# Patch embedding, windowed and anchored linear attention, top-2 expert feed-forward

A Trainium2 kernel in raw Bass, and a series of changes to it. Each change is traced through the code, then its result is given.

The kernel embeds 16 images as 608 tokens, handled as six groups of up to 114 tokens, and runs attention as a software pipeline of GROUPS + 5 = 11 steps. At each step the tensor, vector and scalar queues work on different groups, while the gpsimd queue runs group by group; they hand results over through counting semaphores, with SBUF tensors of two to four slots indexed by the group number. The eight PSUM banks are reused by many stages, and each reuse by real work is ordered, directly or through other waits, after the bank's last reader. Router logits then pick two experts per token, rows are scattered to per-expert tiles in DRAM, and an expert loop over 17 tiles adds weighted answers into `sums`. Filler matmuls on `ones` keep the tensor engine busy between real work; they carry no semaphore.

## The inputs

The reference program's inputs, by name, type and shape:

~~~text
x: float32 [16, 3, 96, 96]
cls_tok: float32 [1, 1, 192]
L0_tok_W_emb: float32 [768, 192]
L0_tok_b_emb: float32 [192]
L0_tok_pos_embedding: float32 [1, 37, 192]
L0_tok_cls_token: float32 [1, 1, 192]
L0_attn_qkv_w: float32 [576, 192]
L0_attn_out_w: float32 [192, 192]
L0_attn_anchor_q: float32 [1, 12, 192]
L0_attn_w_local: float32 []
L0_attn_w_stride: float32 []
L0_attn_w_global: float32 []
L0_ffn_Wg: float32 [192, 8]
L0_ffn_W1: float32 [8, 192, 768]
L0_ffn_b1: float32 [8, 768]
L0_ffn_W2: float32 [8, 768, 192]
L0_ffn_b2: float32 [8, 192]
~~~

## The kernel

This version passes the check below. Parts that the changes do not touch are left out, as marked.

~~~python
from contextlib import ExitStack
import numpy as np
import concourse.bass as bass
from concourse import mybir
F32 = mybir.dt.float32
F32R = mybir.dt.float32r
I32 = mybir.dt.int32
U32 = mybir.dt.uint32
ALU = mybir.AluOpType
ACT = mybir.ActivationFunctionType
AX = mybir.AxisListType
IMAGES = 16
CH, SIDE, PATCH = 3, 96, 16
GRID = SIDE // PATCH
D = 192
SEQ = GRID * GRID + 2
TOK = IMAGES * SEQ
PER = 3
GTOK = PER * SEQ
GROUPS = -(-IMAGES // PER)
HALF = D // 2
HEADS, HD = 12, 16
HH = HEADS // 2
ANCH = 12
HA = HH * ANCH
TW = 2 * HD
PAIRS = HALF // TW
KV = 2 * PER * TW
WIN, STRIDE = 12, 3
KS = 4
KCH = CH * PATCH * PATCH // 128
E, DF = 8, 768
FCH = DF // 128
TOP = 2
SLOTS = 128
REGION = -(-TOK // SLOTS)
EXTRA = (TOP * TOK - 1) // SLOTS
TILES = E + EXTRA
EMPTY = E * REGION
PASS = DF // 2
AHEAD = 4
WARM = 30
HEAD = 128
TAIL = D - HEAD
WIDE = D + TAIL
ROW = WIDE + 2
DIRECT = GROUPS - 3
REPEATS = ((0, 1, 2), (3, 4, 5), (6, 7))
BIAS_LO = 96
END = BIAS_LO + 1
NS = 6
FILL = (
    (0, 0, 0, 0, 0, 0, 0),
    (0, 0, 0, 0, 0, 0, 0),
    (2, 0, 0, 0, 0, 0, 0),
    (0, 0, 3, 1, 2, 0, 0),
    (0, 0, 0, 0, 0, 0, 0),
    (0, 0, 0, 0, 0, 0, 0),
    (0, 0, 1, 0, 0, 2, 2),
    (1, 1, 1, 1, 1, 1, 1),
    (2, 2, 2, 2, 2, 1, 1),
    (2, 0, 1, 0, 0, 2, 1),
    (2, 0, 2, 2, 0, 1, 1),
)
TAIL_FILL = (3, 2, 6, 8)
EPS_LN = 1e-5
EPS_DEN = 1e-6
ROWS = IMAGES * GRID
def group(g):
    n = min(PER, IMAGES - PER * g)
    return g * GTOK, n * SEQ, n
CONSTS = {
    "ident": (128, 128),
    "band": (GTOK + 1, GTOK),
    "blk": (HALF, HALF),
    "ablk": (HA, HALF),
    "parity": (HALF, 2),
# ... lines 78 to 90 left out
OFF = {}
# ... lines 92 to 95 left out
CONST_COLS = _at
# ... lines 97 to 129 left out
def build(nc, x, cls_tok, w_emb, b_emb, pos_emb, cls0, qkv_w, out_w, anchor_q, w_loc, w_str, w_glo,
          wg, w1, b1, w2, b2, consts, out):
    sent = nc.dram_tensor("sent", (EMPTY + 1, SLOTS, ROW), F32).ap()
    sums = nc.dram_tensor("sums", (TOK + SLOTS, D), F32).ap()
    halves = nc.dram_tensor("halves", (2, E, DF), F32).ap()
    with ExitStack() as ctx:
        def pool(stack):
            def sb(name, shape, dt=F32):
                return stack.enter_context(nc.sbuf_tensor(name, shape, dt))
            return sb
        def sem(name):
            return ctx.enter_context(nc.semaphore(name))
        psum = ctx.enter_context(nc.psum_tensor("ps", [128, 8, 512], F32))
# ... lines 143 to 348 left out
        ac_weights = sem("ac_weights")
        ac_anchor_sum = sem("ac_anchor_sum")
        ac_xhat_turned = sem("ac_xhat_turned")
        ac_exp = sem("ac_exp")
        ac_v = sem("ac_v")
        ac_keys_turned = sem("ac_keys_turned")
        ac_local_queries = sem("ac_local_queries")
        ac_strided_queries = sem("ac_strided_queries")
# ... lines 357 to 366 left out
        ac_answers = sem("ac_answers")
        gp = sem("gp")
        gp_anchors = sem("gp_anchors")
        gp_ktok_one = sem("gp_ktok_one")
        gp_blank = sem("gp_blank")
        gp_own = sem("gp_own")
        gp_route_zero = sem("gp_route_zero")
        gp_bias_split = sem("gp_bias_split")
        gp_vexp_zero = sem("gp_vexp_zero")
        gp_masked_values = sem("gp_masked_values")
        gp_head_values = sem("gp_head_values")
        gp_row = sem("gp_row")
        block = ctx.enter_context(nc.Block())
        def patches_of(wh, k):
            return xT[:, k, :].rearrange("p (b s) -> p b s", s=SEQ)[:, :, 2:SEQ].rearrange(
                "p b (i w) -> p w i b", w=GRID)[:, 3 * wh:3 * wh + 3]
        def patch_rows(c, wh):
            return xr[:, 3 * wh:3 * wh + 3, c * PATCH:(c + 1) * PATCH, :]
        def image_rows(c, wh):
            return ximg[:, c, :, 3 * PATCH * wh:3 * PATCH * (wh + 1)].rearrange("p y (w x) -> p w y x", x=PATCH)
        def load_rows(engine, c, i):
            engine.dma_start(ximg[i * IMAGES:(i + 1) * IMAGES, c].rearrange("p y w -> p (y w)"),
                             x.rearrange("b c (i y) w -> c i b (y w)", y=PATCH)[c, i]).then_inc(x_in[c], 16)
        def turned(u):
            return ps[u % 4][:, 0:3 * ROWS].rearrange("p (w i b) -> p w i b", w=3, b=IMAGES)
        def xhat_bank(g):
            return ps[7] if g >= 4 else ps[g % 2]
        def halves_of(bank, n):
            return bank.rearrange("p (i t) -> p i t", i=2)[:, :, 0:n]
        w1lo = w1s[:].bitcast(F32R)
        def patches_over(engine):
            engine.wait_ge(pe_patch_turned, 2 * KCH)
        def turning_over(engine):
            engine.wait_ge(pe_weights_turned, 6)
            engine.wait_ge(pe_base, 1)
        def embedding_over(engine):
            engine.wait_ge(pe_embedded, GROUPS)
        def attention_over(engine):
            engine.wait_ge(pe_heads, GROUPS)
        @block.sync
        def _(sp):
# ... lines 408 to 427 left out
            for e in range(0, E, 2):
                sp.dma_start(w1s[:, e:e + 2, 0], w1[e:e + 2, 0:HEAD].rearrange("e p f -> p e f")).then_inc(w1_in, 16)
                sp.dma_start(w1s[0:TAIL, e:e + 2, 1], w1[e:e + 2, HEAD:D].rearrange("e p f -> p e f")).then_inc(w1_in, 16)
            sp.wait_ge(gp_blank, 1)
            sp.dma_start(sent.rearrange("r p c -> p r c"),
                         blank[:].unsqueeze(1).broadcast_to([SLOTS, EMPTY + 1, ROW])).then_inc(sent_blank, 16)
            sp.dma_start(sums[TOK:], blank[:, 0:D]).then_inc(sums_in, 16)
            def load_w2(e):
                sp.dma_start(w2s[:, e], w2[e].rearrange("(k p) c -> p k c", p=128)).then_inc(w2_in if e < AHEAD else w2_late, 16)
            for e in range(AHEAD):
                load_w2(e)
# ... lines 439 to 477 left out
                sp.wait_ge(added, 16 * (j - NS + 1))
                load_tile(j)
            sp.wait_ge(added, 16 * TILES)
            flat = out.rearrange("b s d -> (b s) d")
            sp.dma_start(flat.rearrange("(q r) c -> q (r c)", q=IMAGES),
                         sums[0:TOK].rearrange("(q r) c -> q (r c)", q=IMAGES)).then_inc(out_done, 16)
            sp.wait_ge(out_done, 16)
        @block.tensor
        def _(pe):
            def hold_clock(bank, count):
                for _ in range(count):
                    pe.matmul(bank[:, 0:128], ones[:, 0:128], ones[:, 0:128], start=True, stop=True)
            def hold_aside(count, bank=ps[7]):
                for _ in range(count):
                    pe.matmul(bank[96:128, 0:256], ones[:, 0:32], ones[:], start=True, stop=True)
            pe.wait_ge(dv_one, 1)
            hold_clock(ps[4], WARM)
            pe.wait_ge(ident_in, 16)
            def turn_patches(k):
                for wh in range(2):
                    u = 2 * k + wh
                    if wh:
                        pe.wait_ge(ac_patch_rows, k // 2 + 1)
                    else:
                        pe.wait_ge(dv_patch_rows, k // 2 + 1)
                    if u >= 4:
                        pe.wait_ge(ac_patches if wh else dv_patches, k - 1)
                    for w in range(3):
                        last = pe.transpose(ps[u % 4][:, w * ROWS:(w + 1) * ROWS],
# ... lines 507 to 564 left out
            def embed(g):
                pe.wait_ge(dv_embedded, g - 1)
                for k in range(KCH):
                    embed_part(g, k)
            def xhat_turn(g):
                t0, n, _ = group(g)
                pe.wait_ge(ac_xhat, g + 1)
                if g >= 4:
                    pe.wait_ge(dv_embedded, GROUPS)
                    pe.wait_ge(ac_xhat_turned, g)
                elif g >= 2:
                    pe.wait_ge(ac_xhat_turned, g - 1)
                for i in range(2):
                    last = pe.transpose(xhat_bank(g)[0:HALF, i * GTOK:i * GTOK + n],
                                        xn[0:n, g, i * HALF:(i + 1) * HALF], ident[0:n, 0:n])
                last.then_inc(pe_xhat_turned, 1)
# ... lines 581 to 584 left out
            def project_qkv(g):
# ... lines 586 to 592 left out
                elif g == 1:
                    pe.wait_ge(dv_features, 1)
                if g >= 1:
                    pe.wait_ge(ac_keys_turned, g)
                for i in range(2):
                    k = HALF + 1 - i
# ... lines 599 to 605 left out
            def project_out(g):
                t0, n, _ = group(g)
                pe.wait_ge(ac_heads, g + 1)
                pe.wait_ge(ac_from_anchors, min(g + 2, GROUPS))
                for i in range(2):
                    last = pe.matmul(ps[0][0:n, 0:D], oT[:, g % 2, i, 0:n], woT[:, i, :], start=(i == 0), stop=(i == 1))
                last.then_inc(pe_projected, 1)
            def outputs(g, i):
                t0, n, imgs = group(g)
                w = n
                pe.wait_ge(dv_keys_values, g + 1)
                pe.wait_ge(dv_windows, 2 * g + 2)
                pe.wait_ge(gp_head_values, 2 * (g + 1))
                pe.wait_ge(ac_from_anchors, g + 1)
                if g >= 1:
                    pe.wait_ge(ac_heads, g)
                else:
                    pe.wait_ge(ac_xhat_turned, GROUPS)
                for a in range(2):
                    for r in range(PAIRS):
                        hh = i * HH + 2 * r + a
                        pe.matmul(ps[7][TW * r:TW * (r + 1), i * GTOK:i * GTOK + w], vexp[0:n, g % 2, hh, :],
                                  at[0:n, g % 2, hh, 0:w], start=(a == 0), stop=False, skip_group_check=True)
                for kind in range(2):
                    for b in range(imgs):
                        cols = slice(b * SEQ, (b + 1) * SEQ)
                        for r in range(PAIRS):
                            rows = slice(TW * r, TW * (r + 1))
                            last = pe.matmul(ps[7][rows, i * GTOK + b * SEQ:i * GTOK + (b + 1) * SEQ],
                                             kvb[rows, g % 2, i, kind * PER + b, :], qx[rows, g % 2, kind, i, cols],
                                             start=False, stop=(kind == 1 and b == imgs - 1), skip_group_check=True)
                if i == 1:
                    last.then_inc(pe_heads, 1)
            def key_sums(g):
                t0, n, _ = group(g)
                pe.wait_ge(dv_features, g + 1)
                if g >= 1:
                    pe.wait_ge(dv_key_sums, g)
                else:
                    pe.wait_ge(ac_weights, 6)
                if g >= 3:
                    pe.wait_ge(dv_windows, 2 * (g - 2))
                pe.matmul(ps[4][0:n, 0:D], band[:, 0:n], ktok[:, g % KS, :], start=True, stop=True)
                pe.matmul(ps[4][0:n, D:2 * D], strided[0:n, 0:n], ktok[0:n, g % KS, :], start=True, stop=True).then_inc(pe_key_sums, 1)
            def turn_keys(g):
                t0, n, imgs = group(g)
                pe.wait_ge(ac_v, g + 1)
                for i in range(2):
                    keys = ktok[0:n, g % KS, i * HALF:(i + 1) * HALF]
                    c = i * (GTOK + PER)
                    pe.transpose(ps[3][0:HALF, c:c + n], keys, ident[0:n, 0:n])
                    last = pe.matmul(ps[3][0:HALF, c + n:c + n + imgs], keys, vmask[0:n, PER:PER + imgs], start=True, stop=True)
                last.then_inc(pe_keys_turned, 1)
            def turn_queries(g):
                t0, n, imgs = group(g)
                pe.wait_ge(dv_queries, g + 1)
                pe.wait_ge(dv_features, min(g + 2, GROUPS))
                for kind in range(2):
                    for i in range(2):
# ... lines 665 to 676 left out
            def through_anchors(g):
                t0, n, imgs = group(g)
                pe.wait_ge(ac_global_queries, g + 1)
                pe.wait_ge(ac_keys_turned, g + 1)
                if g == 0:
                    pe.wait_ge(ac_xhat_turned, 3)
                if g >= 1:
                    pe.wait_ge(ac_from_anchors, g)
                if g >= 2:
                    pe.wait_ge(dv_h2, g - 1)
                for i in range(2):
                    pe.matmul(ps[0][0:HA, i * GTOK:i * GTOK + n], aq[:, i, :], qgT[:, g % 2, i, 0:n],
                              start=True, stop=True)
                for i in range(2):
                    last = pe.matmul(ps[0][0:HA, 256 + i * PER:256 + i * PER + imgs], aq[:, i, :], kT[:, g % 3, i, n:n + imgs],
                                     start=True, stop=True)
                last.then_inc(pe_on_anchors, 1)
            def keys_values(g):
                n = group(g)[1]
                pe.wait_ge(gp_masked_values, 2 * (g + 1))
                if g >= 1:
                    pe.wait_ge(dv_windows, 2 * g)
                for i in range(2):
                    for r in range(PAIRS):
                        c = i * HALF + r * TW
                        last = pe.matmul(ps[5][TW * r:TW * (r + 1), i * KV:(i + 1) * KV], ktok[0:n, g % KS, c:c + TW],
                                         vm[0:n, g % 2, i, r].rearrange("p k c -> p (k c)"), start=True, stop=True)
                last.then_inc(pe_keys_values, 1)
            def scores(g, i):
                t0, n, _ = group(g)
                if i == 0:
                    pe.wait_ge(ac_keys_turned, g + 1)
                    pe.wait_ge(ac_local_queries, g + 1)
                    pe.wait_ge(dv_keys_values, g + 1)
                    pe.wait_ge(dv_key_sums, min(g + 3, GROUPS))
                    if g >= 4:
                        pe.wait_ge(dv_places, g - 3)
                    if g == 0:
                        pe.wait_ge(dv_embedded, GROUPS)
                else:
                    pe.wait_ge(dv_windows, 2 * g + 1)
                for r in range(PAIRS):
                    rows = slice(TW * r, TW * (r + 1))
                    last = pe.matmul(psum[0:n, 4 + r, 0:2 * n], kT[rows, g % 3, i, 0:n], qlb[rows, g % 2, i, :, 0:n],
                                     start=True, stop=True)
                last.then_inc(pe_scores, 1)
            def from_anchors(g):
                t0, n, _ = group(g)
                pe.wait_ge(dv_anchored, g + 1)
                for i in range(2):
                    last = pe.matmul(ps[0][0:HALF, i * GTOK:i * GTOK + n], aqT[:, i].rearrange("p h d -> p (h d)"),
                                     qas[:, g % 2, i, 0:n], start=True, stop=True)
                last.then_inc(pe_from_anchors, 1)
            def x2_turn(g):
                t0, n, _ = group(g)
                pe.wait_ge(ac_x2, g + 1)
                pe.wait_ge(ac_global_queries, min(g + 4, GROUPS))
                if g >= 1:
                    pe.wait_ge(dv_logits, g)
                for i in range(2):
                    last = pe.transpose(ps[1][0:HALF, i * GTOK:i * GTOK + n],
                                        row[0:n, g, 0, i * HALF:(i + 1) * HALF], ident[0:n, 0:n])
                last.then_inc(pe_x2_turned, 1)
            def logits(g):
                t0, n, _ = group(g)
                pe.wait_ge(ac_x2_turned, g + 1)
                for i in range(2):
                    last = pe.matmul(ps[1][0:n, 256:256 + E], x2T[:, g % 2, i, 0:n], wgs[:, i, :],
                                     start=(i == 0), stop=(i == 1))
                last.then_inc(pe_logits, 1)
            def places(g):
                t0, n, _ = group(g)
                pe.wait_ge(dv_both, 2 * g + 1)
                pe.wait_ge(dv_windows, 2 * min(g + 4, GROUPS))
                if g >= 1:
                    pe.wait_ge(dv_places, g)
                pe.matmul(ps[4][0:n, 0:E], before[0:n, 0:n], both[0:n, g, :], start=True, stop=False)
                pe.matmul(ps[4][0:n, 0:E], ones[0:GTOK, 0:n], run[:, g, :], start=False, stop=True).then_inc(pe_places, 1)
            def turn_combine(gs):
                pe.wait_ge(dv_combine, gs[-1] + 1)
                if gs[0] == 0:
                    pe.wait_ge(dv_windows, 2 * GROUPS)
                else:
                    pe.wait_ge(ac_combine_turned, 1)
                for g in gs:
                    n = group(g)[1]
                    last = pe.transpose(ps[5][0:E, (g - gs[0]) * GTOK:(g - gs[0]) * GTOK + n], comb[0:n, g, :], ident[0:n, 0:n])
                last.then_inc(pe_combine_turned, 1)
            def output_biases(gs):
                pe.wait_ge(ac_combine_turned, 1 if gs[0] == 0 else 2)
                if gs[0] == 0:
                    pe.wait_ge(dv_windows, 2 * GROUPS)
                    pe.wait_ge(ac_heads, GROUPS)
                else:
                    pe.wait_ge(dv_places, GROUPS)
                for g in gs:
                    t0, n, _ = group(g)
                    pe.matmul(ps[(6, 7, 4)[g // 2]][0:n, (g % 2) * 256:(g % 2) * 256 + D], cT[:, t0:t0 + n], b2s[:],
                              start=True, stop=True).then_inc(pe_out_bias, 1)
            for t in range(GROUPS + 5):
                if t == 2:
                    pe.wait_ge(dv_embedded, 4)
                if t == 3:
                    pe.wait_ge(wg_in, 32)
                if 0 <= t - 3 < GROUPS:
                    through_anchors(t - 3)
                    keys_values(t - 3)
                hold_aside(FILL[t][0])
                if 0 <= t - 1 < GROUPS:
                    key_sums(t - 1)
                    turn_keys(t - 1)
                if 1 <= t < 4:
                    xhat_turn(t + 1)
                hold_aside(FILL[t][1])
                if 0 <= t - 4 < GROUPS:
                    outputs(t - 4, 0)
                if t == GROUPS + 3:
                    hold_aside(1)
                    x2_turn(GROUPS - 2)
                    hold_aside(2)
                    places(GROUPS - 3)
                hold_aside(FILL[t][2])
                if 0 <= t - 3 < GROUPS:
                    scores(t - 3, 0)
                if 0 <= t - 2 < GROUPS:
                    turn_queries(t - 2)
                if t == 3:
                    xhat_turn(5)
                if 0 <= t - 4 < GROUPS:
                    outputs(t - 4, 1)
                hold_aside(FILL[t][3])
                if 0 <= t - 3 < GROUPS:
                    from_anchors(t - 3)
                if t - 5 == GROUPS - 1 or 0 <= t - 5 < GROUPS - 2:
                    x2_turn(t - 5)
                hold_aside(FILL[t][4])
                if 0 <= t - 3 < GROUPS:
                    scores(t - 3, 1)
                hold_aside(FILL[t][5])
                if 0 <= t - 5 < GROUPS:
                    logits(t - 5)
                if t == GROUPS + 3:
                    hold_aside(1)
                if 0 <= t - 6 < GROUPS - 3:
                    places(t - 6)
                hold_aside(FILL[t][6])
                if 0 <= t - 4 < GROUPS:
                    project_out(t - 4)
                if t == GROUPS + 3:
                    hold_aside(1)
                    places(GROUPS - 2)
                    turn_combine(range(4))
                if 1 <= t < GROUPS - 3:
                    embed(t + 3)
                if t < GROUPS:
                    project_qkv(t)
                if t == 0:
                    turn_anchors()
                    xhat_turn(1)
                    embed(2)
                    embed(3)
            hold_aside(TAIL_FILL[0])
            places(GROUPS - 1)
            pe.wait_ge(dv_both, 2 * GROUPS)
            pe.matmul(ps[0][0:1, 0:E], ones[0:GTOK, 0:1], run[:, GROUPS, :], start=True, stop=True).then_inc(pe_counts, 1)
            output_biases(range(4))
            hold_aside(TAIL_FILL[1], ps[3])
            turn_combine(range(4, GROUPS))
            hold_aside(TAIL_FILL[2], ps[3])
            output_biases(range(4, GROUPS))
            hold_aside(TAIL_FILL[3], ps[3])
            def turn_tokens(j):
                pe.wait_ge(xs_in[j % NS], 16 * (j // NS + 1))
                if j >= 2:
                    pe.wait_ge(dv_x_low, j - 1)
                pe.transpose(ps[j % 2][:, 0:SLOTS], xs[:, j % NS, 0:HEAD], ident)
                pe.transpose(ps[j % 2][:, SLOTS:2 * SLOTS],
                             xs[:, j % NS, HEAD:WIDE],
                             ident).then_inc(pe_tile_turned, 1)
            def of_expert(weights, expert):
                return weights[:, bass.ds(expert, 1)].rearrange("p e f -> p (e f)")
            def hidden(j, expert):
                pe.wait_ge(ac_x_high, j + 1)
                pe.wait_ge(dv_x_low, j + 1)
                for c in range(2):
                    if j >= 1:
                        pe.wait_ge(dv_hidden if c else ac_hidden, j)
                    cols = slice(c * PASS, (c + 1) * PASS)
                    products = ((xhi[:, j % 2, 0, :], w1hi[:, :, 0, cols]),
# ... lines 866 to 873 left out
            def turn_hidden(j):
# ... lines 875 to 877 left out
                for c in range(2):
                    pe.wait_ge(dv_hidden if c else ac_hidden, j + 1)
                    for k in range(3):
                        last = pe.transpose(ps[4 + c][:, k * 128:(k + 1) * 128],
# ... lines 882 to 926 left out
        def _(ve):
            links = [0]
            def link(ins):
                links[0] += 1
                ins.then_inc(dv, 1)
                ve.wait_ge(dv, links[0])
            ve.memset(ones[:], 1.0).then_inc(dv_one, 1)
            ve.memset(posb[0:1, :], 0.0).then_inc(dv_posb_zero, 1)
            ve.memset(xT[:].rearrange("p k (b s) -> p k b s", s=SEQ)[:, :, :, 0:2], 0.0).then_inc(dv_class_zero, 1)
# ... lines 936 to 957 left out
            def blend():
                ve.wait_ge(ac_band_exp, 1)
                link(ve.tensor_reduce(wv[:, 3:4], wv[:, 0:3], AX.X, ALU.add))
                link(ve.reciprocal(wvn[:, 3:4], wv[:, 3:4]))
                link(ve.tensor_scalar(wvn[:, 0:3], wv[:, 0:3], wvn[:, 3:4], None, ALU.mult))
            def blend_masks():
                ve.tensor_scalar(bandw[:], band[0:GTOK, :], wvn[:, 0:1], None, ALU.mult)
                for kind in range(2):
                    link(ve.tensor_scalar(pairw[:, kind * PER:(kind + 1) * PER, :],
                                          const("pair").unsqueeze(1).broadcast_to([HALF, PER, TW]),
                                          wvn[0:HALF, kind + 1:kind + 2], None, ALU.mult))
            def moments(g, n, src):
                link(ve.bn_stats(stats[0:n, g, :], src))
                ve.bn_aggr(mv[0:n, g, :], stats[0:n, g, :]).then_inc(dv_moments, 1)
            ve.wait_ge(ac_base, 1)
            def embedded(g):
                n = group(g)[1]
                ve.wait_ge(pe_embedded, g + 1)
                ve.tensor_tensor(h[0:n, g, :], ps[6 + g % 2][0:n, 0:D], hbase[0:n, :], ALU.add).then_inc(dv_embedded, 1)
                ve.wait_ge(dv_embedded, g + 1)
                moments(g, n, h[0:n, g, :])
            embedded(0)
            embedded(1)
            blend_from_largest()
            def features(g):
                t0, n, _ = group(g)
                src = ps[2][0:n, 0:2 * D]
                ve.wait_ge(pe_qk, g + 1)
                ve.wait_ge(ac_exp, g + 1)
                if g >= KS:
                    ve.wait_ge(pe_keys_values, g - KS + 1)
                ve.scalar_tensor_tensor(qktok[0:n, g % KS, :], src, 1.0, qkexp[0:n, :], ALU.max, ALU.min).then_inc(dv_features, 1)
            def scaled_queries(g):
                t0, n, _ = group(g)
                ve.tensor_tensor(prod[0:n, 2, :], qtok[0:n, g % KS, :], aqs[0:n, :], ALU.mult).then_inc(dv, 1)
                links[0] += 1
                ve.wait_ge(pe_key_sums, g + 1)
                ve.tensor_tensor(prod[0:n, 0:2, :], ps[4][0:n, 0:2 * D].rearrange("p (a c) -> p a c", a=2),
                                 qtok[0:n, g % KS, :].unsqueeze(1).broadcast_to([n, 2, D]), ALU.mult).then_inc(dv_key_sums, 1)
                ve.wait_ge(dv, links[0])
                ve.wait_ge(dv_key_sums, g + 1)
                link(ve.tensor_reduce(den[0:n], prod[0:n].rearrange("p a (h d) -> p a h d", d=HD), AX.X, ALU.add))
                link(ve.tensor_scalar(den[0:n], den[0:n], EPS_DEN, None, ALU.max))
                link(ve.reciprocal(den[0:n], den[0:n]))
                if g >= 2:
                    ve.wait_ge(pe_queries_turned, 2 * (g - 1))
                ve.tensor_tensor(qsc[0:n, g % 2].rearrange("p a (h d) -> p a h d", d=HD),
                                 qtok[0:n, g % KS, :].rearrange("p (h d) -> p h d", d=HD).unsqueeze(1).broadcast_to([n, 3, HEADS, HD]),
                                 den[0:n].unsqueeze(3).broadcast_to([n, 3, HEADS, HD]), ALU.mult).then_inc(dv_queries, 1)
            def over_anchors(g):
                t0, n, imgs = group(g)
                r = reca[:, g % 2, :, 0:imgs]
# ... lines 1010 to 1015 left out
                ve.tensor_tensor(qas[:, g % 2, :, 0:n].rearrange("p i (b s) -> p i b s", s=SEQ),
                                 halves_of(ps[0][0:HA, 0:2 * GTOK], n).rearrange("p i (b s) -> p i b s", s=SEQ),
                                 r.unsqueeze(3).broadcast_to([HA, 2, imgs, SEQ]), ALU.mult).then_inc(dv_anchored, 1)
            def own_blocks(g):
                if g >= 2:
                    ve.wait_ge(pe_heads, g - 1)
                ve.wait_ge(pe_keys_values, g + 1)
                ve.tensor_tensor(kvb[:, g % 2].rearrange("p i k c -> p i (k c)"),
                                 ps[5][0:HALF, 0:2 * KV].rearrange("p (i c) -> p i c", i=2),
                                 pairw[:].rearrange("p k c -> p (k c)").unsqueeze(1).broadcast_to([HALF, 2, KV]),
                                 ALU.mult).then_inc(dv_keys_values, 1)
            def windows(g, i):
                t0, n, _ = group(g)
                ve.wait_ge(pe_scores, 2 * g + i + 1)
                ve.tensor_tensor(at[0:n, g % 2, HH * i:HH * (i + 1), 0:n].rearrange("p (r a) s -> p r a s", a=2),
                                 psum[0:n, 4:7, 0:2 * n].rearrange("p r (a s) -> p r a s", a=2),
                                 bandw[0:n, 0:n].unsqueeze(1).unsqueeze(1).broadcast_to([n, PAIRS, 2, n]),
                                 ALU.mult).then_inc(dv_windows, 1)
            def residual(g):
                t0, n, _ = group(g)
# ... lines 1036 to 1070 left out
            def shares(g):
# ... lines 1072 to 1075 left out
                ve.wait_ge(gp_row, g + 1)
                link(ve.tensor_tensor(row[0:n, g, 1, WIDE:WIDE + 1], row[0:n, g, 0, WIDE:WIDE + 1], share[0:n, g, 0:1], ALU.mult))
            def send(g, placed):
                n = group(g)[1]
                choose = ve.tensor_tensor(pick[0:n], sel[0:n, g], placed.unsqueeze(1).broadcast_to([n, TOP, E]), ALU.mult)
                if g >= DIRECT:
                    choose.then_inc(dv_places, 1)
                    ve.wait_ge(dv_places, g + 1)
                else:
                    link(choose)
                with nc.allow_low_precision(reason="row numbers: whole, one term of each sum is not zero"):
# ... lines 1087 to 1091 left out
                send(g, ps[4][0:group(g)[1], 0:E])
            def combine(g):
                n = group(g)[1]
                link(ve.tensor_scalar(part[0:n], sel[0:n, g, 0, :], row[0:n, g, 0, WIDE:WIDE + 1], None, ALU.mult))
                ve.scalar_tensor_tensor(comb[0:n, g, :], sel[0:n, g, 1, :], row[0:n, g, 1, WIDE:WIDE + 1], part[0:n],
                                        ALU.mult, ALU.add).then_inc(dv_combine, 1)
                ve.wait_ge(dv_combine, g + 1)
            ve.wait_ge(gp_route_zero, 3)
            ve.wait_ge(consts_in, 16)
            ve.wait_ge(gp_ktok_one, 1)
            patches_over(ve)
            for t in range(GROUPS + 5):
                if t == 1:
                    ve.wait_ge(ac_anchor_sum, 1)
                if t == 2:
                    blend_masks()
                if t == 3:
                    turning_over(ve)
                    embedding_over(ve)
                if 0 <= t - 3 < GROUPS:
                    own_blocks(t - 3)
                    over_anchors(t - 3)
                if 0 <= t - 1 < GROUPS:
                    scaled_queries(t - 1)
                if 0 <= t - 3 < GROUPS:
                    windows(t - 3, 0)
# ... lines 1118 to 1219 left out
        def _(ac):
# ... lines 1221 to 1239 left out
            ac.wait_ge(dv_eps, 2)
            def root(g, layer):
                t0, n, _ = group(g)
                u = GROUPS * layer + g + 1
                ac.wait_ge(dv_moments, u)
                ac.activation(rstd[0:n, g:g + 1], mv[0:n, g, 1:2], ACT.Ln, bias=epsv[0:n, 0:1]).then_inc(ac_log, 1)
                ac.activation(shift[0:n, g, 0:1], mv[0:n, g, 0:1], ACT.Copy, scale=-1.0).then_inc(ac_mean, 1)
                ac.wait_ge(ac_log, u)
                ac.activation(rstd[0:n, g:g + 1], rstd[0:n, g:g + 1], ACT.Exp, scale=-0.5).then_inc(ac_root, 1)
                ac.wait_ge(ac_root, u)
                ac.wait_ge(ac_mean, u)
                ac.activation(shift[0:n, g, 1:2], shift[0:n, g, 0:1], ACT.Copy, scale=rstd[0:n, g:g + 1]).then_inc(ac_shift, 1)
                ac.wait_ge(ac_shift, u)
                dst, done = (xn[0:n, g, :], ac_xhat) if layer == 0 else (row[0:n, g, 0, 0:D], ac_x2)
                ac.activation(dst, h[0:n, g, :], ACT.Identity, scale=rstd[0:n, g:g + 1], bias=shift[0:n, g, 1:2]).then_inc(done, 1)
            def xhat_out(g):
                t0, n, _ = group(g)
                ac.wait_ge(pe_xhat_turned, g + 1)
                ac.activation(xhT[0:HALF, :, t0:t0 + n],
                              xhat_bank(g)[0:HALF, 0:2 * GTOK].rearrange("p (i t) -> p i t", i=2)[:, :, 0:n],
                              ACT.Copy).then_inc(ac_xhat_turned, 1)
# ... lines 1261 to 1273 left out
            def anchors_out():
                ac.wait_ge(pe_weights_turned, 5)
                ac.activation(woT[:].rearrange("p i c -> p (i c)"), ps[4][0:HALF, 0:2 * D], ACT.Copy).then_inc(ac_weights, 1)
                ac.wait_ge(pe_weights_turned, 6)
                ac.activation(aqs[:], ps[5][0:GTOK, 160:160 + D], ACT.Copy).then_inc(ac_anchor_sum, 1)
                ac.activation(aq[:].rearrange("p i c -> p (i c)"), ps[5][0:HALF, 0:2 * HA], ACT.Copy).then_inc(ac_weights, 1)
            def heads_out(g):
                t0, n, _ = group(g)
                ac.wait_ge(pe_heads, g + 1)
                if g >= 2:
                    ac.wait_ge(pe_projected, g - 1)
                ac.activation(oT[:, g % 2, :, 0:n],
                              ps[7][0:HALF, 0:2 * GTOK].rearrange("p (i t) -> p i t", i=2)[:, :, 0:n], ACT.Copy).then_inc(ac_heads, 1)
            def spread(g):
# ... lines 1288 to 1301 left out
                ac.activation(qgT[:, g % 2, :, 0:n],
                              ps[1][0:HALF, 0:2 * GTOK].rearrange("p (i t) -> p i t", i=2)[:, :, 0:n], ACT.Copy).then_inc(ac_global_queries, 1)
            def weight(g):
                t0, n, _ = group(g)
                ac.wait_ge(dv_top, g + 1)
                ac.activation(share[0:n, g, 0:1], top[0:n, g, 0:1], ACT.Exp, bias=top[0:n, g, 1:2],
                              scale=-1.0).then_inc(ac_weight_exp, 1)
            def x2_out(g):
                t0, n, _ = group(g)
                ac.wait_ge(pe_x2_turned, g + 1)
                if g >= 2:
                    ac.wait_ge(pe_logits, g - 1)
                ac.activation(x2T[:, g % 2, :, 0:n],
                              ps[1][0:HALF, 0:2 * GTOK].rearrange("p (i t) -> p i t", i=2)[:, :, 0:n],
                              ACT.Copy).then_inc(ac_x2_turned, 1)
            patches_over(ac)
            def combine_out(c):
                lo, hi = 4 * c * GTOK, (4 * GTOK, TOK)[c]
                ac.wait_ge(pe_combine_turned, c + 1)
                ac.activation(cT[:, lo:hi], ps[5][0:E, 0:hi - lo], ACT.Copy).then_inc(ac_combine_turned, 1)
            def weights_high(e):
                ac.activation(w1hi[:, e, 0], w1s[:, e, 0], ACT.Copy)
                ac.activation(w1hi[0:TAIL, e, 1], w1s[0:TAIL, e, 1], ACT.Copy).then_inc(ac_w1_high, 1)
            for t in range(GROUPS + 5):
                if 0 <= t - 1 < GROUPS:
# ... lines 1327 to 1330 left out
                    ac.activation(kT[:, (t - 1) % 3, :, 0:n + imgs],
                                  ps[3][0:HALF, 0:2 * (GTOK + PER)].rearrange("p (i t) -> p i t", i=2)[:, :, 0:n + imgs], ACT.Copy).then_inc(ac_keys_turned, 1)
                if 1 <= t < 4:
                    xhat_out(t + 1)
# ... lines 1335 to 1338 left out
                if t == GROUPS + 3:
                    weight(GROUPS - 3)
                    x2_out(GROUPS - 2)
                if 0 <= t - 4 < GROUPS:
                    heads_out(t - 4)
                if t == GROUPS + 3:
                    attention_over(ac)
                    ac.wait_ge(w1_in, 16 * E)
                    weights_high(0)
                    weight(GROUPS - 2)
                    root(GROUPS - 1, 1)
                    combine_out(0)
                    x2_out(GROUPS - 1)
                    weight(GROUPS - 1)
                if 0 <= t - 5 < GROUPS - 2:
                    x2_out(t - 5)
                if 0 <= t - 3 < GROUPS:
                    g = t - 3
                    t0, n, imgs = group(g)
                    ac.wait_ge(pe_from_anchors, g + 1)
                    if g >= 2:
                        ac.wait_ge(pe_heads, g - 1)
                    ac.activation(qx[:, g % 2, 1, :, 0:n], halves_of(ps[0][0:HALF, 0:2 * GTOK], n), ACT.Copy).then_inc(ac_from_anchors, 1)
                if 0 <= t - 6 < GROUPS - 3:
                    weight(t - 6)
                if t < GROUPS:
                    t0, n, _ = group(t)
                    ac.wait_ge(pe_qk, t + 1)
                    if t >= 1:
                        ac.wait_ge(dv_features, t)
                    ac.activation(qkexp[0:n, :], ps[2][0:n, 0:2 * D], ACT.Exp, bias=epsv[0:n, 1:2]).then_inc(ac_exp, 1)
                    ac.wait_ge(pe_v, t + 1)
                    if t >= 3:
                        ac.wait_ge(gp_head_values, 2 * (t - 2))
                    ac.activation(vtok[0:n, t % 3, :], ps[3][0:n, 0:D], ACT.Copy).then_inc(ac_v, 1)
                if t == 0:
                    anchors_out()
                    xhat_out(1)
                    root(2, 0)
                    turning_over(ac)
                if t + 3 < GROUPS:
                    root(t + 3, 0)
                if 0 <= t - 4 < GROUPS - 1:
                    root(t - 4, 1)
                if t >= GROUPS + 3:
                    weights_high(t - GROUPS - 2)
            weights_high(3)
            weights_high(4)
            def tokens_high(j):
                ac.wait_ge(pe_tile_turned, j + 1)
                if j >= 2:
                    ac.wait_ge(pe_hidden, 2 * (j - 1))
                ac.activation(xhi[:, j % 2], ps[j % 2][:, 0:2 * SLOTS].rearrange("p (i t) -> p i t", i=2), ACT.Copy)
                ac.activation(xend[0:TAIL, j % 2, :], ps[j % 2][0:TAIL, SLOTS:2 * SLOTS], ACT.Copy).then_inc(ac_x_high, 1)
            def weigh(j):
                ac.wait_ge(pe_answers, j + 1)
                if j >= 2:
                    ac.wait_ge(added, 16 * (j - 1))
                ac.activation(ys[:, j % 2, :], ps[6 + j % 2][:, 0:D], ACT.Copy,
                              scale=xs[:, j % NS, WIDE:WIDE + 1]).then_inc(ac_answers, 1)
            weights_high(5)
            combine_out(1)
            tokens_high(0)
            tokens_high(1)
            for j in range(TILES):
# ... lines 1404 to 1411 left out
                if j + 6 < E:
                    weights_high(j + 6)
                ac.wait_ge(pe_hidden_turned, 2 * j + 1)
                if j >= 1:
# ... lines 1416 to 1419 left out
        def _(po):
# ... lines 1421 to 1425 left out
            def link(ins, signal=gp):
                linked[id(signal)] = linked.get(id(signal), 0) + 1
                ins.then_inc(signal, 1)
                po.wait_ge(signal, linked[id(signal)])
# ... lines 1430 to 1447 left out
            def copy_row(g):
                n = group(g)[1]
                po.wait_ge(ac_x2, g + 1)
                link(po.tensor_copy(row[0:n, g, :, D:WIDE], row[0:n, g, 0, HEAD:D].unsqueeze(1).broadcast_to([n, TOP, TAIL])))
                link(po.tensor_copy(row[0:n, g, 1, 0:D], row[0:n, g, 0, 0:D]), gp_row)
            def scatter(g):
                n = group(g)[1]
                po.wait_ge(dv_row, g + 1)
                for k in range(TOP):
                    po.indirect_dma_start(sent.rearrange("r p c -> (r p) c"),
                                          bass.IndirectOffsetOnAxis(ap=index[0:n, g, k:k + 1], axis=0),
                                          row[0:n, g, k, :], None).then_inc(sent_in, 16)
            patches_over(po)
            for g in range(GROUPS):
                t0, n, imgs = group(g)
                if g >= 4:
                    copy_row(g - 4)
                po.wait_ge(ac_v, g + 1)
                if g >= 2:
                    po.wait_ge(pe_keys_values, g - 1)
                for i in range(2):
                    v = vtok[0:n, g % 3, i * HALF:(i + 1) * HALF].rearrange("p (r c) -> p r c", c=TW)
                    link(po.tensor_tensor(vm[0:n, g % 2, i], v.unsqueeze(2).broadcast_to([n, PAIRS, 2 * PER, TW]),
                                          vmask[0:n, :].unsqueeze(1).unsqueeze(3).broadcast_to([n, PAIRS, 2 * PER, TW]),
                                          ALU.mult), gp_masked_values)
                if g == 0:
                    turning_over(po)
                    embedding_over(po)
                    link(po.memset(vexp[:], 0.0), gp_vexp_zero)
                if g >= 2:
# ... lines 1478 to 1501 left out
_INS = ["x", "cls_tok", "L0_tok_W_emb", "L0_tok_b_emb", "L0_tok_pos_embedding", "L0_tok_cls_token",
        "L0_attn_qkv_w", "L0_attn_out_w", "L0_attn_anchor_q", "L0_attn_w_local", "L0_attn_w_stride",
        "L0_attn_w_global", "L0_ffn_Wg", "L0_ffn_W1", "L0_ffn_b1", "L0_ffn_W2", "L0_ffn_b2"]
def kernel(**inputs):
# ... lines 1506 to 1509 left out
    for name in _INS:
        a = np.ascontiguousarray(inputs[name])
        arrays[f"in_{name}"] = a
        args.append(nc.dram_tensor(f"in_{name}", a.shape, mybir.dt.from_np(a.dtype), kind="ExternalInput").ap())
    arrays["in_constants"] = constants()
    args.append(nc.dram_tensor("in_constants", (128, CONST_COLS), F32, kind="ExternalInput").ap())
    args.append(nc.dram_tensor("out", (IMAGES, SEQ, D), F32, kind="ExternalOutput").ap())
# ... lines 1517 to 1520 left out
~~~

## The check

Each version is built for the chip and then run in the instruction-level simulator with its race detector on. The run must end, and the outputs must be finite and agree with the reference within bounds. A version can fail by a data race (a PSUM bank conflict among them), a semaphore race, a deadlock, NaN or inf, wrong values, a read of memory that it has not written, or a refusal by the build. The simulator fills memory that was never written with NaN and refuses most reads of bytes that still belong to an earlier tile.

## Change 1, to the kernel above

~~~diff
--- before.py
+++ after.py
@@ -376,6 +376,7 @@
         gp_masked_values = sem("gp_masked_values")
         gp_head_values = sem("gp_head_values")
         gp_row = sem("gp_row")
+        gp_anchor_products = sem("gp_anchor_products")
         block = ctx.enter_context(nc.Block())
         def patches_of(wh, k):
             return xT[:, k, :].rearrange("p (b s) -> p b s", s=SEQ)[:, :, 2:SEQ].rearrange(
@@ -487,9 +488,9 @@
             def hold_clock(bank, count):
                 for _ in range(count):
                     pe.matmul(bank[:, 0:128], ones[:, 0:128], ones[:, 0:128], start=True, stop=True)
-            def hold_aside(count, bank=ps[7]):
+            def hold_aside(count):
                 for _ in range(count):
-                    pe.matmul(bank[96:128, 0:256], ones[:, 0:32], ones[:], start=True, stop=True)
+                    pe.matmul(ps[7][96:128, 0:256], ones[:, 0:32], ones[:], start=True, stop=True)
             pe.wait_ge(dv_one, 1)
             hold_clock(ps[4], WARM)
             pe.wait_ge(ident_in, 16)
@@ -840,11 +841,11 @@
             pe.wait_ge(dv_both, 2 * GROUPS)
             pe.matmul(ps[0][0:1, 0:E], ones[0:GTOK, 0:1], run[:, GROUPS, :], start=True, stop=True).then_inc(pe_counts, 1)
             output_biases(range(4))
-            hold_aside(TAIL_FILL[1], ps[3])
+            hold_aside(TAIL_FILL[1])
             turn_combine(range(4, GROUPS))
-            hold_aside(TAIL_FILL[2], ps[3])
+            hold_aside(TAIL_FILL[2])
             output_biases(range(4, GROUPS))
-            hold_aside(TAIL_FILL[3], ps[3])
+            hold_aside(TAIL_FILL[3])
             def turn_tokens(j):
                 pe.wait_ge(xs_in[j % NS], 16 * (j // NS + 1))
                 if j >= 2:
@@ -989,12 +990,10 @@
                 ve.scalar_tensor_tensor(qktok[0:n, g % KS, :], src, 1.0, qkexp[0:n, :], ALU.max, ALU.min).then_inc(dv_features, 1)
             def scaled_queries(g):
                 t0, n, _ = group(g)
-                ve.tensor_tensor(prod[0:n, 2, :], qtok[0:n, g % KS, :], aqs[0:n, :], ALU.mult).then_inc(dv, 1)
-                links[0] += 1
                 ve.wait_ge(pe_key_sums, g + 1)
                 ve.tensor_tensor(prod[0:n, 0:2, :], ps[4][0:n, 0:2 * D].rearrange("p (a c) -> p a c", a=2),
                                  qtok[0:n, g % KS, :].unsqueeze(1).broadcast_to([n, 2, D]), ALU.mult).then_inc(dv_key_sums, 1)
-                ve.wait_ge(dv, links[0])
+                ve.wait_ge(gp_anchor_products, g + 1)
                 ve.wait_ge(dv_key_sums, g + 1)
                 link(ve.tensor_reduce(den[0:n], prod[0:n].rearrange("p a (h d) -> p a h d", d=HD), AX.X, ALU.add))
                 link(ve.tensor_scalar(den[0:n], den[0:n], EPS_DEN, None, ALU.max))
@@ -1101,8 +1100,6 @@
             ve.wait_ge(gp_ktok_one, 1)
             patches_over(ve)
             for t in range(GROUPS + 5):
-                if t == 1:
-                    ve.wait_ge(ac_anchor_sum, 1)
                 if t == 2:
                     blend_masks()
                 if t == 3:
@@ -1462,6 +1459,12 @@
                 t0, n, imgs = group(g)
                 if g >= 4:
                     copy_row(g - 4)
+                po.wait_ge(dv_features, g + 1)
+                if g == 0:
+                    po.wait_ge(ac_anchor_sum, 1)
+                else:
+                    po.wait_ge(dv_queries, g)
+                po.tensor_tensor(prod[0:n, 2, :], qtok[0:n, g % KS, :], aqs[0:n, :], ALU.mult).then_inc(gp_anchor_products, 1)
                 po.wait_ge(ac_v, g + 1)
                 if g >= 2:
                     po.wait_ge(pe_keys_values, g - 1)
~~~

The product of qtok and aqs moves from the vector queue to the gpsimd queue under a new semaphore, gp_anchor_products, and the tail's hold_aside matmuls go to ps[7] instead of ps[3]. Two things are to be checked: whether the write of prod[0:n, 2, :] is ordered against both neighbouring tensor_reduce reads without a circular wait, and whether ps[7][96:128, 0:256] holds nothing still needed during the tail.

For group g the gpsimd queue waits on `dv_features` >= g + 1, so `qtok` is written, and for g >= 1 on `dv_queries` >= g. That count is reached by the last instruction of `scaled_queries(g - 1)`, behind its linked `tensor_reduce`, so the old slice has been read. The next `tensor_reduce` stands behind `ve.wait_ge(gp_anchor_products, g + 1)`. `scaled_queries(g)` also waits on `pe_key_sums`, and `key_sums(g)` waits on `dv_features` >= g + 1, so both vector signals precede the vector's wait. The product is ordered on both sides.

`output_biases(range(4))` puts group 2 into `ps[7]`, rows 0:114, columns 0:192. Directly behind it, with no wait, `hold_aside(TAIL_FILL[1])` issues two matmuls with `start=True` into `ps[7][96:128, 0:256]`; `TAIL_FILL[2]` and `TAIL_FILL[3]` add 6 and 8. No later line recomputes group 2's biases. Rows 96 to 113 are tokens 324 to 341, positions 20 to 37 of image 8. They now hold a sum of ones times ones in place of their weighted `b2`, so these outputs are wrong.

Verdict: it gives wrong values.

Result: the version gave wrong values.

~~~text
output 0 (16, 38, 192): relative error 3.962e+01 (under 2e-2 is asked for); farthest at (8, 36, 72): 128.26675415039062 for 0.013647731393575668
~~~

## Change 2, to the kernel above

~~~diff
--- before.py
+++ after.py
@@ -774,14 +774,13 @@
                     pe.matmul(ps[(6, 7, 4)[g // 2]][0:n, (g % 2) * 256:(g % 2) * 256 + D], cT[:, t0:t0 + n], b2s[:],
                               start=True, stop=True).then_inc(pe_out_bias, 1)
             for t in range(GROUPS + 5):
-                if t == 2:
-                    pe.wait_ge(dv_embedded, 4)
                 if t == 3:
                     pe.wait_ge(wg_in, 32)
                 if 0 <= t - 3 < GROUPS:
                     through_anchors(t - 3)
                     keys_values(t - 3)
-                hold_aside(FILL[t][0])
+                if t == 2:
+                    hold_clock(ps[5], 4)
                 if 0 <= t - 1 < GROUPS:
                     key_sums(t - 1)
                     turn_keys(t - 1)
~~~

The tensor queue drops its wait on dv_embedded at t == 2 and the first hold_aside of every step, and issues four hold_clock matmuls into ps[5] at t == 2. Two things are to be checked: whether every read of what turn_anchors left in ps[5] has finished by then, and whether later writes to ps[6] and ps[7] still follow the reads in embedded(g).

The printed reads of what `turn_anchors` left in `ps[5]` are the copies into `aqs` and `aq` in `anchors_out`, at scalar step 0. Behind them in that step, `root(2, 0)` raises `ac_xhat` to 3. At t == 1 the tensor queue calls `xhat_turn(2)`, which waits on `ac_xhat` >= 3. The Trainium skill's PSUM page states that ScalarE's queue is strict FIFO, so both copies precede the fill at t == 2. The ones left behind do no harm: `keys_values(0)` at t == 3 writes rows 0:96, columns 0:384 with `start=True`, which is all that `own_blocks` reads.

`embedded(g)` reads `ps[6 + g % 2]`. The dropped wait guarded the two `FILL[2][0]` matmuls into `ps[7]`, and these are gone too. `embed(5)`, at the end of t == 2, itself waits on `dv_embedded` >= 4. `xhat_turn(4)` waits for 6 before writing `ps[7]`, and `scores(0, 0)` waits for 6 before writing `ps[6]`. The remaining fillers begin with `FILL[3][2]`, behind `xhat_turn(4)`. The order of reads and writes is kept.

Verdict: it passes the check.

Result: the version passed the check.

## Change 3, to the kernel above

~~~diff
--- before.py
+++ after.py
@@ -376,6 +376,7 @@
         gp_masked_values = sem("gp_masked_values")
         gp_head_values = sem("gp_head_values")
         gp_row = sem("gp_row")
+        gp_anchor_products = sem("gp_anchor_products")
         block = ctx.enter_context(nc.Block())
         def patches_of(wh, k):
             return xT[:, k, :].rearrange("p (b s) -> p b s", s=SEQ)[:, :, 2:SEQ].rearrange(
@@ -487,9 +488,9 @@
             def hold_clock(bank, count):
                 for _ in range(count):
                     pe.matmul(bank[:, 0:128], ones[:, 0:128], ones[:, 0:128], start=True, stop=True)
-            def hold_aside(count, bank=ps[7]):
+            def hold_aside(count):
                 for _ in range(count):
-                    pe.matmul(bank[96:128, 0:256], ones[:, 0:32], ones[:], start=True, stop=True)
+                    pe.matmul(ps[7][96:128, 0:256], ones[:, 0:32], ones[:], start=True, stop=True)
             pe.wait_ge(dv_one, 1)
             hold_clock(ps[4], WARM)
             pe.wait_ge(ident_in, 16)
@@ -840,11 +841,11 @@
             pe.wait_ge(dv_both, 2 * GROUPS)
             pe.matmul(ps[0][0:1, 0:E], ones[0:GTOK, 0:1], run[:, GROUPS, :], start=True, stop=True).then_inc(pe_counts, 1)
             output_biases(range(4))
-            hold_aside(TAIL_FILL[1], ps[3])
+            hold_aside(TAIL_FILL[1])
             turn_combine(range(4, GROUPS))
-            hold_aside(TAIL_FILL[2], ps[3])
+            hold_aside(TAIL_FILL[2])
             output_biases(range(4, GROUPS))
-            hold_aside(TAIL_FILL[3], ps[3])
+            hold_aside(TAIL_FILL[3])
             def turn_tokens(j):
                 pe.wait_ge(xs_in[j % NS], 16 * (j // NS + 1))
                 if j >= 2:
@@ -994,7 +995,7 @@
                 ve.wait_ge(pe_key_sums, g + 1)
                 ve.tensor_tensor(prod[0:n, 0:2, :], ps[4][0:n, 0:2 * D].rearrange("p (a c) -> p a c", a=2),
                                  qtok[0:n, g % KS, :].unsqueeze(1).broadcast_to([n, 2, D]), ALU.mult).then_inc(dv_key_sums, 1)
-                ve.wait_ge(dv, links[0])
+                ve.wait_ge(gp_anchor_products, g + 1)
                 ve.wait_ge(dv_key_sums, g + 1)
                 link(ve.tensor_reduce(den[0:n], prod[0:n].rearrange("p a (h d) -> p a h d", d=HD), AX.X, ALU.add))
                 link(ve.tensor_scalar(den[0:n], den[0:n], EPS_DEN, None, ALU.max))
@@ -1101,8 +1102,6 @@
             ve.wait_ge(gp_ktok_one, 1)
             patches_over(ve)
             for t in range(GROUPS + 5):
-                if t == 1:
-                    ve.wait_ge(ac_anchor_sum, 1)
                 if t == 2:
                     blend_masks()
                 if t == 3:
@@ -1462,6 +1461,12 @@
                 t0, n, imgs = group(g)
                 if g >= 4:
                     copy_row(g - 4)
+                po.wait_ge(dv_features, g + 1)
+                if g == 0:
+                    po.wait_ge(ac_anchor_sum, 1)
+                else:
+                    po.wait_ge(dv_queries, g)
+                po.tensor_tensor(prod[0:n, 2, :], qtok[0:n, g % KS, :], aqs[0:n, :], ALU.mult).then_inc(gp_anchor_products, 1)
                 po.wait_ge(ac_v, g + 1)
                 if g >= 2:
                     po.wait_ge(pe_keys_values, g - 1)
~~~

The gpsimd queue gains a product of qtok and aqs signalled by gp_anchor_products, vector waits on that instead of dv and no longer on ac_anchor_sum, and the tail's hold_aside writes ps[7]. Two things are to be checked: whether all writes of prod[0:n, 2, :] are ordered against each other and tensor_reduce, and whether ps[7][96:128, 0:256] holds nothing still needed during the tail.

The gpsimd product waits on `dv_features` >= g + 1 and, for g >= 1, on `dv_queries` >= g, so it follows the `tensor_reduce` of group g - 1. `scaled_queries(g)` keeps its own write of `prod[0:n, 2, :]`, and neither wait covers that one: two writes of one slice are unordered. In the tail, `output_biases(range(4))` puts group 2's biases in `ps[7][0:114, 0:192]`, and `hold_aside(TAIL_FILL[1])` overwrites rows 96 to 113 right behind. Both places are broken.

A third fault is met first. The kept vector product of group 0 reads `aqs`, which `anchors_out` writes and signals by `ac_anchor_sum`; the vector's wait on that is deleted. `features(0)` waits on `ac_exp` >= 1, but that activation comes before the copies into `vtok`, `woT` and `aqs`. The waits on `pe_key_sums` and `gp_anchor_products` stand below the product. So the read of `aqs` is unordered with its write. The instruction reads `aqs` before its own write of `prod` can clash, and the tail comes later still.

Verdict: it fails with a data race.

Result: the version failed with a data race.

~~~text
RaceCondition: Single-core race (core 0)
READ(aqs) without proper synchronization with prior op WRITE(aqs) which is Activation instruction #38, but this READ is only synchronized with Activation instructions through #35.
Prior Instruction I-4106 : ACT Activation wait:S[pe_weights_turned]>=6 out=[dt.float32@aqs_set:[[192, 114], [1, 192]]] in=[dt.float32@ps_set+2720:[[4096, 114], [1, 192]], 0, 1, 0] func=ActivationFunctionType.Copy  update:S[ac_anchor_sum]++1
Current Instruction I-3391 : DVE TensorTensor out=[dt.float32@prod_set+384:[[576, 114], [1, 192]]] in=[dt.float32@qktok_set:[[1536, 114], [1, 192]], dt.float32@aqs_set:[[192, 114], [1, 192]]] op=AluOpType.mult  update:S[dv]++1
~~~

## Change 4, to the kernel above

~~~diff
--- before.py
+++ after.py
@@ -835,16 +835,15 @@
                     xhat_turn(1)
                     embed(2)
                     embed(3)
-            hold_aside(TAIL_FILL[0])
+            hold_clock(ps[3], 6)
             places(GROUPS - 1)
             pe.wait_ge(dv_both, 2 * GROUPS)
             pe.matmul(ps[0][0:1, 0:E], ones[0:GTOK, 0:1], run[:, GROUPS, :], start=True, stop=True).then_inc(pe_counts, 1)
             output_biases(range(4))
-            hold_aside(TAIL_FILL[1], ps[3])
             turn_combine(range(4, GROUPS))
-            hold_aside(TAIL_FILL[2], ps[3])
+            hold_clock(ps[3], 3)
             output_biases(range(4, GROUPS))
-            hold_aside(TAIL_FILL[3], ps[3])
+            hold_clock(ps[3], 6)
             def turn_tokens(j):
                 pe.wait_ge(xs_in[j % NS], 16 * (j // NS + 1))
                 if j >= 2:
~~~

The tail's hold_aside fillers, which wrote ps[7] and ps[3], become hold_clock matmuls into all partitions of ps[3], and the one after the first output_biases is dropped. Two things are to be checked: whether every read of ps[3] has finished before the first hold_clock of the tail, and whether the later expert matmuls that use ps[3] overwrite what the fillers leave there.

The scalar queue reads `ps[3]` for `vtok` and for `kT`, six times each. `turn_keys(5)` at step 6 waits on `ac_v` >= 6. `through_anchors(5)` and `scores(5, 0)` at step 8 wait on `ac_keys_turned` >= 6. The loop runs to step 10, so the first `hold_clock` of the tail comes after the last read. Inside the tail, real results go to `ps[4]`, `ps[0]`, `ps[6]`, `ps[7]` and `ps[5]`, never to bank 3. The removed fillers signalled nothing, and `output_biases` writes `ps[7]` with `start=True`.

Before the diff, eight matmuls of `TAIL_FILL[3]` leave nonzero sums in `ps[3][96:128, 0:256]`, with their written bits set. By the Trainium skill's PSUM page, a matmul without `first_mm` would add onto those, so the kernel that passes must clear them at the start of its expert products. The stationary operand `xhi[:, j % 2, 0, :]` has 128 columns, hence 128 output rows under a single flag. The clearing therefore reaches all four quadrants, including the rows that `hold_clock` newly fills.

Verdict: it passes the check.

Result: the version passed the check.

## Change 5, on top of change 4

~~~diff
--- before.py
+++ after.py
@@ -49,20 +49,6 @@
 BIAS_LO = 96
 END = BIAS_LO + 1
 NS = 6
-FILL = (
-    (0, 0, 0, 0, 0, 0, 0),
-    (0, 0, 0, 0, 0, 0, 0),
-    (2, 0, 0, 0, 0, 0, 0),
-    (0, 0, 3, 1, 2, 0, 0),
-    (0, 0, 0, 0, 0, 0, 0),
-    (0, 0, 0, 0, 0, 0, 0),
-    (0, 0, 1, 0, 0, 2, 2),
-    (1, 1, 1, 1, 1, 1, 1),
-    (2, 2, 2, 2, 2, 1, 1),
-    (2, 0, 1, 0, 0, 2, 1),
-    (2, 0, 2, 2, 0, 1, 1),
-)
-TAIL_FILL = (3, 2, 6, 8)
 EPS_LN = 1e-5
 EPS_DEN = 1e-6
 ROWS = IMAGES * GRID
@@ -487,9 +473,6 @@
             def hold_clock(bank, count):
                 for _ in range(count):
                     pe.matmul(bank[:, 0:128], ones[:, 0:128], ones[:, 0:128], start=True, stop=True)
-            def hold_aside(count, bank=ps[7]):
-                for _ in range(count):
-                    pe.matmul(bank[96:128, 0:256], ones[:, 0:32], ones[:], start=True, stop=True)
             pe.wait_ge(dv_one, 1)
             hold_clock(ps[4], WARM)
             pe.wait_ge(ident_in, 16)
@@ -774,28 +757,30 @@
                     pe.matmul(ps[(6, 7, 4)[g // 2]][0:n, (g % 2) * 256:(g % 2) * 256 + D], cT[:, t0:t0 + n], b2s[:],
                               start=True, stop=True).then_inc(pe_out_bias, 1)
             for t in range(GROUPS + 5):
-                if t == 2:
-                    pe.wait_ge(dv_embedded, 4)
                 if t == 3:
                     pe.wait_ge(wg_in, 32)
                 if 0 <= t - 3 < GROUPS:
                     through_anchors(t - 3)
                     keys_values(t - 3)
-                hold_aside(FILL[t][0])
+                if t == 2:
+                    hold_clock(ps[5], 4)
                 if 0 <= t - 1 < GROUPS:
                     key_sums(t - 1)
                     turn_keys(t - 1)
                 if 1 <= t < 4:
                     xhat_turn(t + 1)
-                hold_aside(FILL[t][1])
+                if t == GROUPS + 2:
+                    pe.wait_ge(ac_keys_turned, GROUPS)
+                    hold_clock(ps[3], 4)
+                if t == GROUPS + 3:
+                    hold_clock(ps[3], 3)
                 if 0 <= t - 4 < GROUPS:
                     outputs(t - 4, 0)
                 if t == GROUPS + 3:
-                    hold_aside(1)
+                    hold_clock(ps[3], 1)
                     x2_turn(GROUPS - 2)
-                    hold_aside(2)
+                    hold_clock(ps[3], 3)
                     places(GROUPS - 3)
-                hold_aside(FILL[t][2])
                 if 0 <= t - 3 < GROUPS:
                     scores(t - 3, 0)
                 if 0 <= t - 2 < GROUPS:
@@ -804,26 +789,28 @@
                     xhat_turn(5)
                 if 0 <= t - 4 < GROUPS:
                     outputs(t - 4, 1)
-                hold_aside(FILL[t][3])
+                if t == GROUPS + 4:
+                    hold_clock(ps[3], 8)
                 if 0 <= t - 3 < GROUPS:
                     from_anchors(t - 3)
                 if t - 5 == GROUPS - 1 or 0 <= t - 5 < GROUPS - 2:
                     x2_turn(t - 5)
-                hold_aside(FILL[t][4])
+                if t == GROUPS + 2:
+                    hold_clock(ps[3], 4)
                 if 0 <= t - 3 < GROUPS:
                     scores(t - 3, 1)
-                hold_aside(FILL[t][5])
+                if t >= GROUPS + 3:
+                    hold_clock(ps[3], 1)
                 if 0 <= t - 5 < GROUPS:
                     logits(t - 5)
                 if t == GROUPS + 3:
-                    hold_aside(1)
+                    hold_clock(ps[3], 1)
                 if 0 <= t - 6 < GROUPS - 3:
                     places(t - 6)
-                hold_aside(FILL[t][6])
                 if 0 <= t - 4 < GROUPS:
                     project_out(t - 4)
                 if t == GROUPS + 3:
-                    hold_aside(1)
+                    hold_clock(ps[3], 2)
                     places(GROUPS - 2)
                     turn_combine(range(4))
                 if 1 <= t < GROUPS - 3:
~~~

FILL, TAIL_FILL and hold_aside are deleted, hold_clock matmuls into ps[5] and ps[3] take over at chosen steps, and the tensor queue's dv_embedded wait at t == 2 gives way to an ac_keys_turned wait at t == GROUPS + 2. Two things are to be checked: whether ps[5] has been fully read when t == 2 fills it, and whether ps[3] has been fully read from t == GROUPS + 2 on.

Before t == 2 the printed readers of `ps[5]` are the copies into `aqs` and `aq` in `anchors_out`. Later in that scalar step `root(2, 0)` raises `ac_xhat` to 3, and `xhat_turn(2)` at tensor step 1 waits for 3, so the bank is free. `keys_values(0)` at step 3 rewrites rows 0:96 and columns 0:384, all that `own_blocks` reads, with `start=True`. The dropped `dv_embedded` wait guarded a filler into `ps[7]` that no longer exists. `embed(5)` still waits for 4, and `xhat_turn(4)` and `scores(0, 0)` wait for 6.

`turn_keys(5)` at step 6 writes the pipeline's last data to `ps[3]`, behind `ac_v` >= 6. Its copy into `kT` raises `ac_keys_turned` to 6. The new wait at step 8 asks for 6, which `through_anchors(5)` asked for at the head of the same step, so it adds no dependence. The fillers of steps 8 to 10 follow it and signal nothing. The tail still ends in `hold_clock(ps[3], 6)`, so the expert loop meets the same bank contents as in the version it starts from.

Verdict: it passes the check.

Result: the version passed the check.

## Change 6, on top of change 5

~~~diff
--- before.py
+++ after.py
@@ -1345,8 +1345,10 @@
                     if g >= 2:
                         ac.wait_ge(pe_heads, g - 1)
                     ac.activation(qx[:, g % 2, 1, :, 0:n], halves_of(ps[0][0:HALF, 0:2 * GTOK], n), ACT.Copy).then_inc(ac_from_anchors, 1)
-                if 0 <= t - 6 < GROUPS - 3:
-                    weight(t - 6)
+                if 0 <= t - 4 < GROUPS:
+                    x2_out(t - 4)
+                if 0 <= t - 5 < GROUPS - 3:
+                    weight(t - 5)
                 if t < GROUPS:
                     t0, n, _ = group(t)
                     ac.wait_ge(pe_qk, t + 1)
@@ -1357,6 +1359,8 @@
                     if t >= 3:
                         ac.wait_ge(gp_head_values, 2 * (t - 2))
                     ac.activation(vtok[0:n, t % 3, :], ps[3][0:n, 0:D], ACT.Copy).then_inc(ac_v, 1)
+                if 0 <= t - 3 < GROUPS:
+                    heads_out(t - 3)
                 if t == 0:
                     anchors_out()
                     xhat_out(1)
@@ -1364,10 +1368,15 @@
                     turning_over(ac)
                 if t + 3 < GROUPS:
                     root(t + 3, 0)
-                if 0 <= t - 4 < GROUPS - 1:
-                    root(t - 4, 1)
-                if t >= GROUPS + 3:
-                    weights_high(t - GROUPS - 2)
+                if t == GROUPS + 2:
+                    attention_over(ac)
+                    ac.wait_ge(w1_in, 16 * E)
+                    weights_high(0)
+                if t == GROUPS + 3:
+                    combine_out(0)
+                    weight(GROUPS - 1)
+                    weights_high(1)
+                    weights_high(2)
             weights_high(3)
             weights_high(4)
             def tokens_high(j):
~~~

In the scalar queue's loop, calls to x2_out, weight, heads_out, weights_high and combine_out are added, most of them at earlier steps, and the root(t - 4, 1) and trailing weights_high calls are removed. Two things are to be checked: whether each group gets exactly one root(g, 1), heads_out, x2_out and weight, so that ac_x2 and ac_heads count correctly, and whether the waits on pe_heads and pe_x2_turned can be met in this order.

`heads_out(t - 4)` stays at steps 4 to 9 and `heads_out(t - 3)` is added at steps 3 to 8, so every group is copied twice. `x2_out` also comes twice per group, and `weight(5)` twice. Of the printed `root(g, 1)` calls only `root(GROUPS - 1, 1)` at step 9 remains. `x2_out(0)` at step 4 waits on `pe_x2_turned` >= 1, `x2_turn(0)` waits on `ac_x2` >= 1, and the only printed call that raises it stands behind `x2_out(0)` on the scalar queue. Neither place holds.

The double copy is met before that hang, since `heads_out(t - 4)` stands above `x2_out(t - 4)` in step 4. `heads_out(0)` at step 3 waits on `pe_heads` >= 1 and writes `oT[:, 0, :, 0:114]`; step 4 repeats it with the same wait. `project_out(0)` waits on `ac_heads`, but also on `ac_from_anchors` >= 2, raised only behind the second copy, so no printed wait reports the first copy back. The two writes of `oT` are unordered: a data race. They carry equal values, but the race detector refuses the pair all the same.

Verdict: it fails with a data race.

Result: the version failed with a data race.

~~~text
RaceCondition: Single-core race (core 0)
WRITE(oT) without proper synchronization with prior op WRITE(oT) which is Activation instruction #83, but this WRITE is only synchronized with Activation instructions through #82.
Prior Instruction I-4175 : ACT Activation wait:S[pe_heads]>=1 out=[dt.float32@oT_set:[[456, 96], [1, 228]]] in=[dt.float32@ps_set+3584:[[4096, 96], [1, 228]], 0, 1, 0] func=ActivationFunctionType.Copy  update:S[ac_heads]++1
Current Instruction I-4189 : ACT Activation wait:S[pe_heads]>=1 out=[dt.float32@oT_set:[[456, 96], [1, 228]]] in=[dt.float32@ps_set+3584:[[4096, 96], [1, 228]], 0, 1, 0] func=ActivationFunctionType.Copy  update:S[ac_heads]++1
~~~
